# A change to a kernel

A Trainium2 kernel in Tile for eight cores. Each change is traced through the code before it is run; then its result is given, and at the end why.

## The inputs

From the reference program:

~~~python
kernel_name = 'mk_seq_postln_d1_jaxref_r4_711e97'
~~~

The reference program's inputs, by name, type and shape, before any split over the cores:

~~~text
L0_attn_x: bfloat16 [2, 2048, 256]
L0_attn_Wq: bfloat16 [256, 512]
L0_attn_Wk: bfloat16 [256, 512]
L0_attn_Wv: bfloat16 [256, 256]
L0_attn_Wo: bfloat16 [256, 256]
L0_attn_lambda_q1: bfloat16 [16]
L0_attn_lambda_k1: bfloat16 [16]
L0_attn_lambda_q2: bfloat16 [16]
L0_attn_lambda_k2: bfloat16 [16]
L0_attn_gamma: bfloat16 [256]
L0_attn_beta: bfloat16 [256]
L0_ffn_rn_g: bfloat16 [256]
L0_ffn_rn_b: bfloat16 [256]
L0_ffn_router_w: bfloat16 [8, 256]
L0_ffn_router_b: bfloat16 [8]
L0_ffn_ln_g: bfloat16 [8, 256]
L0_ffn_ln_b: bfloat16 [8, 256]
L0_ffn_w1: bfloat16 [8, 256, 1024]
L0_ffn_b1: bfloat16 [8, 1024]
L0_ffn_w2: bfloat16 [8, 1024, 256]
L0_ffn_b2: bfloat16 [8, 256]
~~~

## The kernel

This version passes the check below.

~~~python
import math
import numpy as np
import concourse.bass as bass
import concourse.tile as tile
from concourse import mybir
F32 = mybir.dt.float32
BF = mybir.dt.bfloat16
I32 = mybir.dt.int32
U32 = mybir.dt.uint32
ALU = mybir.AluOpType
ACT = mybir.ActivationFunctionType
AX = mybir.AxisListType
PSUM = bass.MemoryType.PSUM
N_CORES = 8
B, S, D, H, E, I = 2, 2048, 256, 16, 8, 1024
HD = 16
QN = 512
NB = 4
KT = 16
CH = 3
EPS = 1e-5
LAMBDA_INIT = 0.8 - 0.6 * math.exp(-0.3 * 11)
def input_shard_spec():
    return {"L0_attn_x": ("core_a", None, None)}
def kernel(tc: tile.TileContext, ins: dict, outs: list) -> None:
    nc = tc.nc
    x = ins["L0_attn_x"]
    out = outs[0]
    g = {k.replace("L0_attn_", "").replace("L0_ffn_", ""): v for k, v in ins.items()}
    mask_np = np.zeros((128, 2), np.float32)
    for p in range(128):
        mask_np[p, (p // 16) % 2] = 1.0
    mask_d = nc.inline_tensor(mask_np, name="mask_c")
    sel_np = np.zeros((E, E, 128), np.float32)
    for e in range(E):
        sel_np[e, e, :] = 1.0 / 256.0
    sel_d = nc.inline_tensor(sel_np, name="sel_c")
    iota_d = nc.inline_tensor(np.tile(np.arange(8, dtype=np.float32), (128, 1)), name="iota_c")
    from contextlib import ExitStack
    with ExitStack() as st:
        cp = st.enter_context(tc.tile_pool(name="const", bufs=1))
        wp = st.enter_context(tc.tile_pool(name="work", bufs=2))
        pp = st.enter_context(tc.tile_pool(name="probs", bufs=4))
        psb = st.enter_context(tc.tile_pool(name="psb", bufs=2, space=PSUM))
        psa = st.enter_context(tc.tile_pool(name="psa", bufs=1, space=PSUM))
        psm = st.enter_context(tc.tile_pool(name="psm", bufs=1, space=PSUM))
        def big(nm):
            return psb.tile([128, CH * 512], F32, name=nm, tag="big")
        def misc(shape, dt=F32, nm="misc"):
            return psm.tile(shape, dt, name=nm, tag="misc")
        pid = nc.sync.partition_id()
        xg = []
        for j in range(4):
            t = cp.tile([128, 4, D], BF, name=f"xg{j}")
            off = ((pid + j) % 4) * 512
            nc.sync.dma_start(out=t[:], in_=x[0, bass.ds(off, 512), :].rearrange("(t p) d -> p t d", p=128))
            xg.append(t)
        identf = cp.tile([128, 128], F32, name="identf")
        nc.gpsimd.memset(identf[:], 0.0)
        nc.gpsimd.affine_select(out=identf[:], in_=identf[:], pattern=[[-1, 128]], compare_op=ALU.not_equal, fill=1.0, base=0, channel_multiplier=1)
        ident = cp.tile([128, 128], BF, name="ident")
        nc.vector.tensor_copy(out=ident[:], in_=identf[:])
        V = [cp.tile([128, 4, H, HD + 1], BF, name=f"v{j}") for j in range(4)]
        for j in range(4):
            nc.gpsimd.memset(V[j][:], 1.0)
        ones = cp.tile([128, 128], BF, name="ones")
        nc.gpsimd.memset(ones[:], 1.0)
        nhalf = cp.tile([128, 2], F32, name="nhalf")
        nc.gpsimd.memset(nhalf[:], -0.5)
        econ = cp.tile([128, 1], F32, name="econ")
        nc.gpsimd.memset(econ[:], math.e)
        mask = cp.tile([128, 2], F32, name="mask")
        nc.scalar.dma_start(out=mask[:], in_=mask_d[:, :])
        def load_w(nm, cols, eng):
            t = cp.tile([128, 2, cols], BF, name="w_" + nm)
            eng.dma_start(out=t[:], in_=g[nm][:, :].rearrange("(k p) c -> p k c", p=128))
            return t
        wq = load_w("Wq", 512, nc.scalar)
        wk = load_w("Wk", 512, nc.scalar)
        wv = load_w("Wv", 256, nc.scalar)
        wo = load_w("Wo", 256, nc.gpsimd)
        lam_in = cp.tile([128, 4, HD], BF, name="lam_in")
        for i, nm in enumerate(["lambda_q1", "lambda_k1", "lambda_q2", "lambda_k2"]):
            nc.gpsimd.dma_start(out=lam_in[:, i, :], in_=g[nm][None, :].broadcast_to([128, HD]))
        gam = cp.tile([128, D], BF, name="gam")
        nc.gpsimd.dma_start(out=gam[:], in_=g["gamma"][None, :].broadcast_to([128, D]))
        bet = cp.tile([128, D], BF, name="bet")
        nc.gpsimd.dma_start(out=bet[:], in_=g["beta"][None, :].broadcast_to([128, D]))
        rb = cp.tile([128, E], BF, name="rb")
        nc.gpsimd.dma_start(out=rb[:], in_=g["router_b"][None, :].broadcast_to([128, E]))
        iota = cp.tile([128, 8], F32, name="iota")
        nc.gpsimd.dma_start(out=iota[:], in_=iota_d[:, :])
        prm = cp.tile([32, D], BF, name="prm")
        nc.gpsimd.memset(prm[:], 0.0)
        nc.gpsimd.dma_start(out=prm[0:8, :], in_=g["ln_g"][:, :])
        nc.gpsimd.dma_start(out=prm[8:16, :], in_=g["ln_b"][:, :])
        nc.gpsimd.dma_start(out=prm[16:24, :], in_=g["router_w"][:, :])
        nc.gpsimd.dma_start(out=prm[24:25, :], in_=g["rn_g"][None, :])
        nc.gpsimd.dma_start(out=prm[25:26, :], in_=g["rn_b"][None, :])
        b1 = cp.tile([E, I], BF, name="b1")
        nc.gpsimd.dma_start(out=b1[:], in_=g["b1"][:, :])
        sel = cp.tile([E, E, 128], BF, name="sel")
        nc.gpsimd.dma_start(out=sel[:], in_=sel_d[:, :, :])
        b2 = cp.tile([E, D], BF, name="b2")
        nc.gpsimd.dma_start(out=b2[:], in_=g["b2"][:, :])
        w1 = []
        w2 = []
        for e in range(E):
            t = cp.tile([128, 2, I], BF, name=f"w1_{e}")
            nc.sync.dma_start(out=t[:], in_=g["w1"][e].rearrange("(k p) c -> p k c", p=128))
            w1.append(t)
        for e in range(E):
            t = cp.tile([128, 8, D], BF, name=f"w2_{e}")
            nc.sync.dma_start(out=t[:], in_=g["w2"][e].rearrange("(i p) d -> p i d", p=128))
            w2.append(t)
        xT = [cp.tile([128, 2, 512], BF, name=f"xT{j}") for j in range(4)]
        KTt = [[cp.tile([128, 512], BF, name=f"kt{m}_{j}") for j in range(4)] for m in range(4)]
        QZ = [cp.tile([128, 2, QN], BF, name=f"qz{m}") for m in range(4)]
        def transpose_x(j, split=False):
            ps = misc([128, 2, 512], BF, "xt_ps")
            for t in range(4):
                for k in range(2):
                    nc.tensor.transpose(ps[:, k, t * 128:(t + 1) * 128], xg[j][:, t, k * 128:(k + 1) * 128], ident[:])
            nc.vector.tensor_copy(out=xT[j][:], in_=ps[:])
        def q_mm(ps, m, c0, c1):
            for k in range(2):
                nc.tensor.matmul(ps, lhsT=wq[:, k, m * 128:(m + 1) * 128], rhs=xT[0][:, k, c0:c1], start=(k == 0), stop=(k == 1))
        def q_proj(m, c0, c1, ps):
            q_mm(ps, m, c0, c1)
            for s in range(2):
                nc.vector.tensor_scalar(out=QZ[m][:, s, c0:c1], in0=ps, scalar1=mask[:, s:s + 1], scalar2=None, op0=ALU.mult)
        def k_proj(ps, m, j, eng=None):
            for k in range(2):
                nc.tensor.matmul(ps, lhsT=wk[:, k, m * 128:(m + 1) * 128], rhs=xT[j][:, k, :], start=(k == 0), stop=(k == 1))
            if eng is None:
                nc.vector.tensor_copy(out=KTt[m][j][:], in_=ps)
            else:
                nc.scalar.copy(out=KTt[m][j][:], in_=ps)
        def v_proj(ps, j, h, act=False):
            for t in range(2):
                for k in range(2):
                    nc.tensor.matmul(ps[:, t * 256:(t + 1) * 256], lhsT=xT[j][:, k, (2 * h + t) * 128:(2 * h + t + 1) * 128], rhs=wv[:, k, :],
                                     start=(k == 0 and t == 0), stop=(k == 1), skip_group_check=True)
            dst = V[j][:, 2 * h:2 * h + 2, :, 0:HD]
            src = ps.rearrange("p (t h d) -> p t h d", t=2, h=H)
            if act:
                nc.scalar.copy(out=dst, in_=src)
            else:
                nc.vector.tensor_copy(out=dst, in_=src)
        transpose_x(0)
        q_proj(0, 0, 128, psa.tile([128, 512], F32, name="acc")[:, 0:128])
        k_proj(big("k0_ps")[:, 0:512], 0, 0, eng="act")
        def startup_piece(ci, ps):
            if ci == 0:
                v_proj(ps, 0, 0)
                transpose_x(1)
            elif ci == 1:
                v_proj(ps, 0, 1)
            elif ci == 2:
                k_proj(ps, 0, 1)
                transpose_x(2)
            elif ci == 3:
                v_proj(ps, 1, 0)
            elif ci == 4:
                v_proj(ps, 1, 1)
            elif ci == 5:
                k_proj(ps, 0, 2)
                transpose_x(3)
            elif ci == 6:
                v_proj(ps, 2, 0)
            elif ci == 7:
                v_proj(ps, 2, 1)
            elif ci == 8:
                k_proj(ps, 0, 3)
            elif ci == 9:
                v_proj(ps, 3, 0)
            elif ci == 10:
                v_proj(ps, 3, 1)
            elif ci == 11:
                q_proj(0, 128, 512, ps[:, 0:384])
            elif ci == 12:
                q_proj(1, 0, 512, ps)
        prod = wp.tile([128, 2, HD], F32, name="lprod")
        lsum = wp.tile([128, 2], F32, name="lsum")
        nlam = cp.tile([128, 1], F32, name="nlam")
        lv = lam_in[:].rearrange("p (a b) d -> p a b d", a=2)
        nc.vector.tensor_tensor(out=prod[:], in0=lv[:, :, 0, :], in1=lv[:, :, 1, :], op=ALU.mult)
        nc.vector.tensor_reduce(out=lsum[:], in_=prod[:], axis=AX.X, op=ALU.add)
        nc.scalar.activation(out=lsum[:], in_=lsum[:], func=ACT.Exp)
        nc.vector.tensor_tensor(out=nlam[:], in0=lsum[:, 1:2], in1=lsum[:, 0:1], op=ALU.subtract)
        nc.vector.tensor_scalar(out=nlam[:], in0=nlam[:], scalar1=-LAMBDA_INIT, scalar2=None, op0=ALU.add)
        prmT = cp.tile([128, 2, 32], F32, name="prmT")
        dgb = cp.tile([128, 2, E], F32, name="dgb")
        rwT = cp.tile([128, 2, E], F32, name="rwT")
        rbias = cp.tile([128, E], F32, name="rbias")
        def prep_params():
            ps = misc([128, 2, 32], BF, "prm_ps")
            for k in range(2):
                nc.tensor.transpose(ps[:, k, :], prm[:, k * 128:(k + 1) * 128], ident[0:32, 0:32])
            nc.vector.tensor_copy(out=prmT[:], in_=ps[:])
            nc.vector.tensor_tensor(out=dgb[:], in0=prmT[:, :, 8:16], in1=prmT[:, :, 0:8], op=ALU.subtract)
            nc.vector.tensor_scalar(out=dgb[:], in0=dgb[:], scalar1=1.0 / 256.0, scalar2=None, op0=ALU.mult)
            for k in range(2):
                nc.vector.tensor_scalar(out=rwT[:, k, :], in0=prmT[:, k, 16:24], scalar1=prmT[:, k, 24:25], scalar2=None, op0=ALU.mult)
            ps = misc([128, E], F32, "rb_ps")
            for k in range(2):
                bb = wp.tile([128, 128], F32, name="rnb_b")
                nc.vector.tensor_scalar(out=bb[:], in0=ones[:], scalar1=prmT[:, k, 25:26], scalar2=None, op0=ALU.mult)
                nc.tensor.matmul(ps[:], lhsT=bb[:], rhs=prmT[:, k, 16:24], start=(k == 0), stop=(k == 1))
            nc.vector.tensor_tensor(out=rbias[:], in0=ps[:], in1=rb[:], op=ALU.add)
            for b in range(NB):
                nc.gpsimd.tensor_tensor(out=xb[:, b, :], in0=xg[0][:, b, :], in1=bet[:], op=ALU.add)
        xb = cp.tile([128, NB, D], F32, name="xb")
        def prep_w1(e, h):
            ps = misc([128, 512], F32, "beta_ps")
            for k in range(2):
                bb = wp.tile([128, 128], BF, name="dgb_b")
                nc.vector.tensor_scalar(out=bb[:], in0=ones[:], scalar1=dgb[:, k, e:e + 1], scalar2=None, op0=ALU.mult)
                nc.tensor.matmul(ps[:], lhsT=bb[:], rhs=w1[e][:, k, h * 512:(h + 1) * 512], start=(k == 0), stop=False)
            nc.tensor.matmul(ps[:], lhsT=sel[:, e, :], rhs=b1[:, h * 512:(h + 1) * 512], start=False, stop=True)
            for k in range(2):
                sl = w1[e][:, k, h * 512:(h + 1) * 512]
                nc.vector.scalar_tensor_tensor(out=sl, in0=sl, scalar=prmT[:, k, e:e + 1], in1=ps[:], op0=ALU.mult, op1=ALU.add)
        def rsqrt(v, n):
            y = wp.tile([128, n], F32, name=f"rs_o{n}")
            nc.gpsimd.tensor_tensor(out=y[:], in0=v, in1=nhalf[:, 0:n], op=ALU.pow)
            return y[:]
        def stats(src):
            s6 = wp.tile([128, 6], F32, name="bn6")
            mv = wp.tile([128, 2], F32, name="bn2")
            nc.vector.bn_stats(out=s6[:], in_=src)
            nc.vector.bn_aggr(out=mv[:], in_=s6[:])
            return mv
        asb = [cp.tile([128, D], BF, name=f"asb{b}") for b in range(NB)]
        def finalize(b, m, acc):
            av = acc[:, 0:136].rearrange("p (u c) -> p u c", u=8)
            rec = wp.tile([128, 4, 2], F32, name="rec")
            nc.vector.reciprocal(out=rec[:].rearrange("p a b -> p (a b)"), in_=av[:, :, HD])
            nc.vector.tensor_scalar(out=rec[:, :, 1], in0=rec[:, :, 1], scalar1=nlam[:, 0:1], scalar2=None, op0=ALU.mult)
            tmp = wp.tile([128, 4, 2, HD], F32, name="atmp")
            nc.vector.tensor_tensor(out=tmp[:].rearrange("p a b d -> p (a b) d"), in0=av[:, :, 0:HD],
                                    in1=rec[:].rearrange("p a b -> p (a b)").unsqueeze(2).broadcast_to([128, 8, HD]), op=ALU.mult)
            nc.vector.tensor_tensor(out=asb[b][:, m * 64:(m + 1) * 64].rearrange("p (a d) -> p a d", a=4),
                                    in0=tmp[:, :, 0, :], in1=tmp[:, :, 1, :], op=ALU.add)
        xnT = [cp.tile([128, 2, 128], BF, name=f"xnT{b}") for b in range(NB)]
        comb = [cp.tile([128, E], F32, name=f"comb{b}") for b in range(NB)]
        yac = [cp.tile([128, D], F32, name=f"yac{b}") for b in range(NB)]
        hG = [cp.tile([128, 64, 128], BF, name=f"hG{b}") for b in range(1)]
        yout = [cp.tile([128, D], BF, name=f"yout{b}") for b in range(NB)]
        every = [cp.tile([128, N_CORES, D], BF, name=f"every{b}") for b in range(NB)]
        def post(b):
            ps = misc([128, 2, 128], BF, "at_ps")
            for k in range(2):
                nc.tensor.transpose(ps[:, k, :], asb[b][:, k * 128:(k + 1) * 128], ident[:])
            aT = wp.tile([128, 2, 128], BF, name="aT")
            nc.vector.tensor_copy(out=aT[:], in_=ps[:])
            ps = misc([128, D], F32, "wo_ps")
            for k in range(2):
                nc.tensor.matmul(ps[:], lhsT=aT[:, k, :], rhs=wo[:, k, :], start=(k == 0), stop=(k == 1))
            mv = stats(ps[:])
            ve = wp.tile([128, 1], F32, name="ve")
            nc.vector.tensor_scalar(out=ve[:], in0=mv[:, 1:2], scalar1=EPS, scalar2=None, op0=ALU.add)
            r = rsqrt(ve[:], 1)
            t = wp.tile([128, D], F32, name="ln_t")
            nc.vector.scalar_tensor_tensor(out=t[:], in0=ps[:], scalar=mv[:, 0:1], in1=gam[:], op0=ALU.subtract, op1=ALU.mult)
            y = wp.tile([128, D], F32, name="ln_y")
            nc.vector.scalar_tensor_tensor(out=y[:], in0=t[:], scalar=r, in1=xb[:, b, :], op0=ALU.mult, op1=ALU.add)
            mv = stats(y[:])
            vv = wp.tile([128, 2], F32, name="vv")
            nc.vector.tensor_scalar(out=vv[:, 0:1], in0=mv[:, 1:2], scalar1=1.0 + EPS, scalar2=EPS * EPS, op0=ALU.mult, op1=ALU.add)
            nc.vector.tensor_scalar(out=vv[:, 1:2], in0=mv[:, 1:2], scalar1=EPS, scalar2=None, op0=ALU.add)
            r = rsqrt(vv[:], 2)
            xn = wp.tile([128, D], F32, name="xn")
            nc.vector.tensor_scalar(out=xn[:], in0=y[:], scalar1=mv[:, 0:1], scalar2=r[:, 0:1], op0=ALU.subtract, op1=ALU.mult)
            hid = wp.tile([128, D], F32, name="hid")
            nc.gpsimd.tensor_scalar(out=hid[:], in0=y[:], scalar1=mv[:, 0:1], scalar2=r[:, 1:2], op0=ALU.subtract, op1=ALU.mult)
            ps = misc([128, 2, 128], F32, "xn_ps")
            for k in range(2):
                nc.tensor.transpose(ps[:, k, :], xn[:, k * 128:(k + 1) * 128], identf[:])
            nc.vector.tensor_scalar(out=xnT[b][:], in0=ps[:], scalar1=1.0, scalar2=None, op0=ALU.add)
            xnf = wp.tile([128, 2, 128], F32, name="xnf")
            nc.vector.tensor_copy(out=xnf[:], in_=ps[:])
            ps = misc([128, E], F32, "lg_ps")
            for k in range(2):
                nc.tensor.matmul(ps[:], lhsT=xnf[:, k, :], rhs=rwT[:, k, :], start=(k == 0), stop=(k == 1))
            lg = wp.tile([128, E], F32, name="lg")
            nc.vector.tensor_tensor(out=lg[:], in0=ps[:], in1=rbias[:], op=ALU.add)
            mx = wp.tile([128, 8], F32, name="mx")
            nc.vector.max(out=mx[:], in_=lg[:])
            ix = wp.tile([128, 8], U32, name="ix")
            nc.vector.max_index(out=ix[:], in_max=mx[:], in_values=lg[:])
            ixf = wp.tile([128, 8], F32, name="ixf")
            nc.vector.tensor_copy(out=ixf[:], in_=ix[:])
            ww = wp.tile([128, 2], F32, name="ww")
            nc.vector.tensor_tensor(out=ww[:, 1:2], in0=mx[:, 1:2], in1=mx[:, 0:1], op=ALU.subtract)
            nc.gpsimd.tensor_tensor(out=ww[:, 1:2], in0=econ[:], in1=ww[:, 1:2], op=ALU.pow)
            nc.vector.tensor_scalar(out=ww[:, 0:1], in0=ww[:, 1:2], scalar1=1.0, scalar2=None, op0=ALU.add)
            nc.vector.reciprocal(out=ww[:, 0:1], in_=ww[:, 0:1])
            nc.vector.tensor_tensor(out=ww[:, 1:2], in0=ww[:, 1:2], in1=ww[:, 0:1], op=ALU.mult)
            c2 = wp.tile([128, 8], F32, name="c2")
            nc.vector.tensor_scalar(out=comb[b][:], in0=iota[:], scalar1=ixf[:, 0:1], scalar2=ww[:, 0:1], op0=ALU.is_equal, op1=ALU.mult)
            nc.vector.tensor_scalar(out=c2[:], in0=iota[:], scalar1=ixf[:, 1:2], scalar2=ww[:, 1:2], op0=ALU.is_equal, op1=ALU.mult)
            nc.vector.tensor_tensor(out=comb[b][:], in0=comb[b][:], in1=c2[:], op=ALU.add)
            cb = wp.tile([128, E], BF, name="cb")
            nc.vector.tensor_copy(out=cb[:], in_=comb[b][:])
            ps = misc([E, 128], BF, "ct_ps")
            nc.tensor.transpose(ps[:], cb[:], ident[:])
            cT = wp.tile([E, 128], BF, name="cT")
            nc.vector.tensor_copy(out=cT[:], in_=ps[:])
            ps = misc([128, D], F32, "b2_ps")
            nc.tensor.matmul(ps[:], lhsT=cT[:], rhs=b2[:], start=True, stop=True)
            nc.vector.tensor_tensor(out=yac[b][:], in0=ps[:], in1=hid[:], op=ALU.add)
        def ffn1_chunk(b, c0):
            G = hG[0]
            c1 = min(64, c0 + 4 * CH)
            ps = big("g1_ps")
            for c in range(c0, c1):
                e, i = divmod(c, 8)
                for k in range(2):
                    nc.tensor.matmul(ps[:, (c - c0) * 128:(c - c0 + 1) * 128], lhsT=w1[e][:, k, i * 128:(i + 1) * 128],
                                     rhs=xnT[b][:, k, :], start=(k == 0 and (c - c0) % 4 == 0), stop=(k == 1), skip_group_check=True)
            nc.scalar.activation(out=G[:, c0:c1, :].rearrange("p c t -> p (c t)"), in_=ps[:, 0:(c1 - c0) * 128], func=ACT.Gelu)
            return c1
        def ffn1(b):
            c = 0
            while c < 64:
                c = ffn1_chunk(b, c)
        g2ps = {}
        def ffn2(b, e, half, alt=False):
            G = hG[0]
            if half == 0:
                g2ps[b, e] = psa.tile([128, 512], F32, name="acc")[:, 0:D] if alt else misc([128, D], F32, "g2_ps")[:]
            ps = g2ps[b, e]
            for i in range(4 * half, 4 * half + 4):
                nc.tensor.matmul(ps, lhsT=G[:, e * 8 + i, :], rhs=w2[e][:, i, :], start=(i == 0), stop=(i == 7))
            if half == 1:
                nc.vector.scalar_tensor_tensor(out=yac[b][:], in0=ps, scalar=comb[b][:, e:e + 1], in1=yac[b][:], op0=ALU.mult, op1=ALU.add)
        from concourse.kernels.custom_comms.mesh import tile_mesh_allgather_device
        of = out[:, :, :].rearrange("n s d -> (n s) d").rearrange("(r b p) d -> p r b d", p=128, b=NB)
        def final(b):
            mv = stats(yac[b][:])
            ve = wp.tile([128, 1], F32, name="ve2")
            nc.vector.tensor_scalar(out=ve[:], in0=mv[:, 1:2], scalar1=EPS, scalar2=None, op0=ALU.add)
            r = rsqrt(ve[:], 1)
            nc.vector.tensor_scalar(out=yout[b][:], in0=yac[b][:], scalar1=mv[:, 0:1], scalar2=r, op0=ALU.subtract, op1=ALU.mult)
            tile_mesh_allgather_device(tc, every[b][:], yout[b][:], "R p f -> S p R f", replica_groups=[list(range(N_CORES))])
            nc.sync.dma_start(out=of[:, :, b, :], in_=every[b][:])
        banks = [(b, m, kp, hh) for b in range(NB) for m in range(4) for kp in range(KT // 2) for hh in range(4)]
        NST = 32
        chunks = [banks[i:i + 2] for i in range(0, NST, 2)] + [banks[i:i + CH] for i in range(NST, len(banks), CH)]
        accs = {}
        def qk(ci):
            ps = big("s_ps")
            for r in range(2):
                for j, (b, m, kp, hh) in enumerate(chunks[ci]):
                    kt = 2 * kp + r
                    rows = slice(32 * hh, 32 * hh + 32)
                    nc.tensor.matmul(ps[:, j * 512 + r * 256:j * 512 + r * 256 + 256],
                                     lhsT=KTt[m][kt // 4][rows, (kt % 4) * 128:(kt % 4 + 1) * 128],
                                     rhs=QZ[m][rows, :, b * 128:(b + 1) * 128], start=(r == 0), stop=True, skip_group_check=True)
            if ci * 2 < NST:
                startup_piece(ci, ps[:, 1024:1536])
            return ps
        def exp(ci, ps):
            n = len(chunks[ci]) * 512
            p = pp.tile([128, CH * 512], BF, name="p_sb")
            nc.scalar.activation(out=p[:, 0:n], in_=ps[:, 0:n], func=ACT.Exp, scale=0.25)
            return p
        def av(ci, p):
            for j, (b, m, kp, hh) in enumerate(chunks[ci]):
                if (b, m) not in accs:
                    accs[(b, m)] = psa.tile([128, 512], F32, name="acc")
                acc = accs[(b, m)]
                h = m * 4 + hh
                for r in range(2):
                    kt = 2 * kp + r
                    for s in range(2):
                        u = 2 * hh + s
                        o = j * 512 + r * 256 + s * 128
                        nc.tensor.matmul(acc[:, u * 17:(u + 1) * 17], lhsT=p[:, o:o + 128],
                                         rhs=V[kt // 4][:, kt % 4, h, :], start=(kt == 0 and u == 0), stop=(kt == KT - 1), skip_group_check=True)
                if kp == KT // 2 - 1 and hh == 3:
                    finalize(b, m, acc)
        work = {}
        def at(ci, fn, *a):
            work.setdefault(ci, []).append((fn, a))
        def k_late(m, j):
            k_proj(misc([128, 512], F32, "k_ps")[:], m, j)
        def q_late(m):
            q_proj(m, 0, 512, misc([128, 512], F32, "q_ps")[:])
        n0 = NST // 2
        gl = 32.0 / CH
        for j in range(4):
            at(9 + j, k_late, 1, j)
        for m in range(2, 4):
            base = n0 + int((m - 2) * gl)
            at(base + 1, q_late, m)
            for j in range(4):
                at(base + 2 + 2 * j, k_late, m, j)
        at(n0 + 10, prep_params)
        for e in range(E):
            for h in range(2):
                at(n0 + 18 + (e * 2 + h) * 3 // 2, prep_w1, e, h)
        for b in range(NB - 1):
            base = n0 + int(((b + 1) * 4 - 1) * gl) + 3
            at(base, post, b)
            at(base + 12, ffn1, b)
            for e in range(E):
                at(base + 14 + 2 * e, ffn2, b, e, 0)
                at(base + 15 + 2 * e, ffn2, b, e, 1)
            at(base + 16 + 2 * E, final, b)
        n = len(chunks)
        pend = []
        s_ps = qk(0)
        for ci in range(n):
            p = exp(ci, s_ps)
            if ci + 1 < n:
                s_ps = qk(ci + 1)
            pend.append((ci, p))
            if len(pend) > 1:
                av(*pend.pop(0))
            for fn, a in work.get(ci, []):
                fn(*a)
        for pr in pend:
            av(*pr)
        b = NB - 1
        post(b)
        c, done = 0, 0
        while c < 64:
            c = ffn1_chunk(b, c)
            while done < (c - 12) // 8 or (c == 64 and done < E):
                ffn2(b, done, 0, alt=done % 2 == 1)
                ffn2(b, done, 1)
                done += 1
        final(b)
~~~

## The check

Each version is built for the chip and then run in the instruction-level simulator with its race detector on. The run must end, and the outputs must be finite and agree with the reference within bounds. A version can fail by a data race, a semaphore race, a deadlock, NaN or inf, wrong values, a read of memory that it has not written, or a refusal by the build. The simulator fills memory that was never written with NaN and refuses most reads of bytes that still belong to an earlier tile. Tile gives a tile its slot at its first write; tiles of one tag take their slots in the order in which the code first writes them, while other ready work may be reordered; a deadlock over slots is found when the kernel is built. The race detector takes semaphore waits and drains, with what follows from them, as order. Queue order serves between TensorE's matmuls and transposes, except in the row-tile case below; on another engine it does not order a compute instruction's write after an earlier compute instruction's read, whatever the distance. It also counts as data races, when nothing orders them, two engines on one PSUM bank and 32-partition quadrant, reads included; two matmuls from different row tiles of one tiling mode into one bank and quadrant; and two Pool instructions in which different Q7 cores both read or both write the same 16 partitions, the cores being counted from each operand's start partition. A wait on an engine's compute instruction covers its earlier compute instructions. Most reads of SBUF or PSUM bytes last written under another tensor's name are refused, padding included.

## Change 1, to the kernel above

~~~diff
--- before.py
+++ after.py
@@ -35,6 +35,10 @@
     for e in range(E):
         sel_np[e, e, :] = 1.0 / 256.0
     sel_d = nc.inline_tensor(sel_np, name="sel_c")
+    ind_np = np.zeros((128, 8), np.float32)
+    for p in range(128):
+        ind_np[p, p // 16] = 1.0
+    ind_d = nc.inline_tensor(ind_np, name="ind_c")
     iota_d = nc.inline_tensor(np.tile(np.arange(8, dtype=np.float32), (128, 1)), name="iota_c")
     from contextlib import ExitStack
     with ExitStack() as st:
@@ -44,6 +48,9 @@
         psb = st.enter_context(tc.tile_pool(name="psb", bufs=2, space=PSUM))
         psa = st.enter_context(tc.tile_pool(name="psa", bufs=1, space=PSUM))
         psm = st.enter_context(tc.tile_pool(name="psm", bufs=1, space=PSUM))
+        early = ExitStack()
+        ep = early.enter_context(tc.tile_pool(name="early", bufs=1))
+        ew = early.enter_context(tc.tile_pool(name="earlyw", bufs=2))
         def big(nm):
             return psb.tile([128, CH * 512], F32, name=nm, tag="big")
         def misc(shape, dt=F32, nm="misc"):
@@ -51,7 +58,7 @@
         pid = nc.sync.partition_id()
         xg = []
         for j in range(4):
-            t = cp.tile([128, 4, D], BF, name=f"xg{j}")
+            t = ep.tile([128, 4, D], BF, name=f"xg{j}")
             off = ((pid + j) % 4) * 512
             nc.sync.dma_start(out=t[:], in_=x[0, bass.ds(off, 512), :].rearrange("(t p) d -> p t d", p=128))
             xg.append(t)
@@ -62,7 +69,7 @@
         nc.vector.tensor_copy(out=ident[:], in_=identf[:])
         V = [cp.tile([128, 4, H, HD + 1], BF, name=f"v{j}") for j in range(4)]
         for j in range(4):
-            nc.gpsimd.memset(V[j][:], 1.0)
+            nc.gpsimd.memset(V[j][:, :, :, HD:HD + 1], 1.0)
         ones = cp.tile([128, 128], BF, name="ones")
         nc.gpsimd.memset(ones[:], 1.0)
         nhalf = cp.tile([128, 2], F32, name="nhalf")
@@ -71,38 +78,40 @@
         nc.gpsimd.memset(econ[:], math.e)
         mask = cp.tile([128, 2], F32, name="mask")
         nc.scalar.dma_start(out=mask[:], in_=mask_d[:, :])
-        def load_w(nm, cols, eng):
-            t = cp.tile([128, 2, cols], BF, name="w_" + nm)
+        def load_w(nm, cols, eng, pool):
+            t = pool.tile([128, 2, cols], BF, name="w_" + nm)
             eng.dma_start(out=t[:], in_=g[nm][:, :].rearrange("(k p) c -> p k c", p=128))
             return t
-        wq = load_w("Wq", 512, nc.scalar)
-        wk = load_w("Wk", 512, nc.scalar)
-        wv = load_w("Wv", 256, nc.scalar)
-        wo = load_w("Wo", 256, nc.gpsimd)
+        wk = load_w("Wk", 512, nc.scalar, ep)
+        wq = load_w("Wq", 512, nc.scalar, ep)
+        wv = load_w("Wv", 256, nc.scalar, ep)
         lam_in = cp.tile([128, 4, HD], BF, name="lam_in")
         for i, nm in enumerate(["lambda_q1", "lambda_k1", "lambda_q2", "lambda_k2"]):
-            nc.gpsimd.dma_start(out=lam_in[:, i, :], in_=g[nm][None, :].broadcast_to([128, HD]))
-        gam = cp.tile([128, D], BF, name="gam")
-        nc.gpsimd.dma_start(out=gam[:], in_=g["gamma"][None, :].broadcast_to([128, D]))
+            nc.sync.dma_start(out=lam_in[:, i, :], in_=g[nm][None, :].broadcast_to([128, HD]))
+        ind = cp.tile([128, 8], BF, name="ind")
+        nc.gpsimd.dma_start(out=ind[:], in_=ind_d[:, :])
         bet = cp.tile([128, D], BF, name="bet")
-        nc.gpsimd.dma_start(out=bet[:], in_=g["beta"][None, :].broadcast_to([128, D]))
-        rb = cp.tile([128, E], BF, name="rb")
-        nc.gpsimd.dma_start(out=rb[:], in_=g["router_b"][None, :].broadcast_to([128, E]))
-        iota = cp.tile([128, 8], F32, name="iota")
-        nc.gpsimd.dma_start(out=iota[:], in_=iota_d[:, :])
+        nc.sync.dma_start(out=bet[:], in_=g["beta"][None, :].broadcast_to([128, D]))
         prm = cp.tile([32, D], BF, name="prm")
         nc.gpsimd.memset(prm[:], 0.0)
-        nc.gpsimd.dma_start(out=prm[0:8, :], in_=g["ln_g"][:, :])
-        nc.gpsimd.dma_start(out=prm[8:16, :], in_=g["ln_b"][:, :])
-        nc.gpsimd.dma_start(out=prm[16:24, :], in_=g["router_w"][:, :])
-        nc.gpsimd.dma_start(out=prm[24:25, :], in_=g["rn_g"][None, :])
-        nc.gpsimd.dma_start(out=prm[25:26, :], in_=g["rn_b"][None, :])
+        nc.sync.dma_start(out=prm[0:8, :], in_=g["ln_g"][:, :])
+        nc.sync.dma_start(out=prm[8:16, :], in_=g["ln_b"][:, :])
+        nc.sync.dma_start(out=prm[16:24, :], in_=g["router_w"][:, :])
+        nc.sync.dma_start(out=prm[24:25, :], in_=g["rn_g"][None, :])
+        nc.sync.dma_start(out=prm[25:26, :], in_=g["rn_b"][None, :])
+        gam = cp.tile([128, D], BF, name="gam")
+        nc.sync.dma_start(out=gam[:], in_=g["gamma"][None, :].broadcast_to([128, D]))
+        rb = cp.tile([128, E], BF, name="rb")
+        nc.sync.dma_start(out=rb[:], in_=g["router_b"][None, :].broadcast_to([128, E]))
+        wo = load_w("Wo", 256, nc.sync, cp)
+        iota = cp.tile([128, 8], F32, name="iota")
+        nc.sync.dma_start(out=iota[:], in_=iota_d[:, :])
         b1 = cp.tile([E, I], BF, name="b1")
-        nc.gpsimd.dma_start(out=b1[:], in_=g["b1"][:, :])
+        nc.sync.dma_start(out=b1[:], in_=g["b1"][:, :])
         sel = cp.tile([E, E, 128], BF, name="sel")
         nc.gpsimd.dma_start(out=sel[:], in_=sel_d[:, :, :])
         b2 = cp.tile([E, D], BF, name="b2")
-        nc.gpsimd.dma_start(out=b2[:], in_=g["b2"][:, :])
+        nc.sync.dma_start(out=b2[:], in_=g["b2"][:, :])
         w1 = []
         w2 = []
         for e in range(E):
@@ -113,7 +122,8 @@
             t = cp.tile([128, 8, D], BF, name=f"w2_{e}")
             nc.sync.dma_start(out=t[:], in_=g["w2"][e].rearrange("(i p) d -> p i d", p=128))
             w2.append(t)
-        xT = [cp.tile([128, 2, 512], BF, name=f"xT{j}") for j in range(4)]
+        xT = [ep.tile([128, 2, 512], BF, name=f"xT{j}") for j in range(4)]
+        xb = cp.tile([128, NB, D], F32, name="xb")
         KTt = [[cp.tile([128, 512], BF, name=f"kt{m}_{j}") for j in range(4)] for m in range(4)]
         QZ = [cp.tile([128, 2, QN], BF, name=f"qz{m}") for m in range(4)]
         def transpose_x(j, split=False):
@@ -147,9 +157,11 @@
                 nc.scalar.copy(out=dst, in_=src)
             else:
                 nc.vector.tensor_copy(out=dst, in_=src)
+        ET = mybir.EngineType
+        st.enter_context(tc.manual_schedule(engines={ET.PE, ET.Activation, ET.DVE}))
         transpose_x(0)
+        k_proj(big("k0_ps")[:, 0:512], 0, 0, eng="act")
         q_proj(0, 0, 128, psa.tile([128, 512], F32, name="acc")[:, 0:128])
-        k_proj(big("k0_ps")[:, 0:512], 0, 0, eng="act")
         def startup_piece(ci, ps):
             if ci == 0:
                 v_proj(ps, 0, 0)
@@ -180,15 +192,16 @@
                 q_proj(0, 128, 512, ps[:, 0:384])
             elif ci == 12:
                 q_proj(1, 0, 512, ps)
-        prod = wp.tile([128, 2, HD], F32, name="lprod")
-        lsum = wp.tile([128, 2], F32, name="lsum")
         nlam = cp.tile([128, 1], F32, name="nlam")
-        lv = lam_in[:].rearrange("p (a b) d -> p a b d", a=2)
-        nc.vector.tensor_tensor(out=prod[:], in0=lv[:, :, 0, :], in1=lv[:, :, 1, :], op=ALU.mult)
-        nc.vector.tensor_reduce(out=lsum[:], in_=prod[:], axis=AX.X, op=ALU.add)
-        nc.scalar.activation(out=lsum[:], in_=lsum[:], func=ACT.Exp)
-        nc.vector.tensor_tensor(out=nlam[:], in0=lsum[:, 1:2], in1=lsum[:, 0:1], op=ALU.subtract)
-        nc.vector.tensor_scalar(out=nlam[:], in0=nlam[:], scalar1=-LAMBDA_INIT, scalar2=None, op0=ALU.add)
+        def lam_fn():
+            prod = wp.tile([128, 2, HD], F32, name="lprod")
+            lsum = wp.tile([128, 2], F32, name="lsum")
+            lv = lam_in[:].rearrange("p (a b) d -> p a b d", a=2)
+            nc.vector.tensor_tensor(out=prod[:], in0=lv[:, :, 0, :], in1=lv[:, :, 1, :], op=ALU.mult)
+            nc.vector.tensor_reduce(out=lsum[:], in_=prod[:], axis=AX.X, op=ALU.add)
+            nc.scalar.activation(out=lsum[:], in_=lsum[:], func=ACT.Exp)
+            nc.vector.tensor_tensor(out=nlam[:], in0=lsum[:, 1:2], in1=lsum[:, 0:1], op=ALU.subtract)
+            nc.vector.tensor_scalar(out=nlam[:], in0=nlam[:], scalar1=-LAMBDA_INIT, scalar2=None, op0=ALU.add)
         prmT = cp.tile([128, 2, 32], F32, name="prmT")
         dgb = cp.tile([128, 2, E], F32, name="dgb")
         rwT = cp.tile([128, 2, E], F32, name="rwT")
@@ -210,7 +223,6 @@
             nc.vector.tensor_tensor(out=rbias[:], in0=ps[:], in1=rb[:], op=ALU.add)
             for b in range(NB):
                 nc.gpsimd.tensor_tensor(out=xb[:, b, :], in0=xg[0][:, b, :], in1=bet[:], op=ALU.add)
-        xb = cp.tile([128, NB, D], F32, name="xb")
         def prep_w1(e, h):
             ps = misc([128, 512], F32, "beta_ps")
             for k in range(2):
@@ -242,18 +254,95 @@
                                     in1=rec[:].rearrange("p a b -> p (a b)").unsqueeze(2).broadcast_to([128, 8, HD]), op=ALU.mult)
             nc.vector.tensor_tensor(out=asb[b][:, m * 64:(m + 1) * 64].rearrange("p (a d) -> p a d", a=4),
                                     in0=tmp[:, :, 0, :], in1=tmp[:, :, 1, :], op=ALU.add)
-        xnT = [cp.tile([128, 2, 128], BF, name=f"xnT{b}") for b in range(NB)]
+        GROUPS = [(0, 1), (2,), (3,)]
+        GOF = {0: (0, 0), 1: (0, 1), 2: (1, 0), 3: (2, 0)}
+        xnT = [cp.tile([128, 2, 128 * len(gr)], BF, name=f"xnT{i}") for i, gr in enumerate(GROUPS)]
         comb = [cp.tile([128, E], F32, name=f"comb{b}") for b in range(NB)]
         yac = [cp.tile([128, D], F32, name=f"yac{b}") for b in range(NB)]
-        hG = [cp.tile([128, 64, 128], BF, name=f"hG{b}") for b in range(1)]
         yout = [cp.tile([128, D], BF, name=f"yout{b}") for b in range(NB)]
-        every = [cp.tile([128, N_CORES, D], BF, name=f"every{b}") for b in range(NB)]
-        def post(b):
+        aslow = [cp.tile([128, D], BF, name=f"aslow{b}") for b in range(NB)]
+        for b in range(NB):
+            nc.gpsimd.memset(aslow[b][:], 0.0)
+        red = cp.tile([8, 4, 8], F32, name="red")
+        flag = cp.tile([128, 1], I32, name="flag")
+        LIM = (4.0 * 60.0) ** 2
+        def g_sq(m, j):
+            ps = misc([8, 512], F32, "sq_ps")
+            if j < 4:
+                sq = ew.tile([128, 512], BF, name="ksq")
+                nc.gpsimd.tensor_tensor(out=sq[:], in0=KTt[m][j][:], in1=KTt[m][j][:], op=ALU.mult)
+                nc.tensor.matmul(ps[:], lhsT=ind[:], rhs=sq[:], start=True, stop=True)
+            else:
+                for s in range(2):
+                    sq = ew.tile([128, 512], BF, name="ksq")
+                    nc.gpsimd.tensor_tensor(out=sq[:], in0=QZ[m][:, s, :], in1=QZ[m][:, s, :], op=ALU.mult)
+                    nc.tensor.matmul(ps[:], lhsT=ind[:], rhs=sq[:], start=(s == 0), stop=(s == 1))
+            nc.vector.tensor_reduce(out=red[:, m, j:j + 1], in_=ps[:], axis=AX.X, op=ALU.max)
+        def g_flag():
+            bd = wp.tile([8, 4], F32, name="g_bd")
+            nc.vector.tensor_reduce(out=bd[:], in_=red[:, :, 0:4], axis=AX.X, op=ALU.max)
+            nc.vector.tensor_tensor(out=bd[:], in0=bd[:], in1=red[:, :, 4], op=ALU.mult)
+            nc.vector.tensor_scalar(out=bd[:], in0=bd[:], scalar1=LIM, scalar2=None, op0=ALU.is_le)
+            ok = wp.tile([8, 1], F32, name="g_ok")
+            nc.vector.tensor_reduce(out=ok[:], in_=bd[:], axis=AX.X, op=ALU.min)
+            nc.vector.tensor_scalar(out=ok[:], in0=ok[:], scalar1=-1.0, scalar2=1.0, op0=ALU.mult, op1=ALU.add)
+            un = wp.tile([8, 128], BF, name="g_un")
+            nc.vector.tensor_scalar(out=un[:], in0=ones[0:8, :], scalar1=ok[:, 0:1], scalar2=None, op0=ALU.mult)
+            ps = misc([128, 1], F32, "fl_ps")
+            nc.tensor.matmul(ps[:], lhsT=un[:], rhs=ones[0:8, 0:1], start=True, stop=True)
+            nc.vector.tensor_copy(out=flag[:], in_=ps[:])
+        def slow_head(b, m, hh, s, t0):
+            rows = slice(32 * hh, 32 * hh + 32)
+            h = m * 4 + hh
+            ps = big("sl_ps")
+            qs = QZ[m][rows, s, b * 128:(b + 1) * 128]
+            mx = wp.tile([128, 4], F32, name="sl_mx")
+            for j in range(4):
+                nc.tensor.matmul(ps[:, 0:512], lhsT=qs, rhs=KTt[m][j][rows, :], start=True, stop=True)
+                nc.vector.tensor_reduce(out=mx[:, j:j + 1], in_=ps[:, 0:512], axis=AX.X, op=ALU.max)
+            nm = wp.tile([128, 1], F32, name="sl_nm")
+            nc.vector.tensor_reduce(out=nm[:], in_=mx[:], axis=AX.X, op=ALU.max)
+            nc.vector.tensor_scalar(out=nm[:], in0=nm[:], scalar1=-0.25, scalar2=None, op0=ALU.mult)
+            o = ps[:, 1024:1024 + HD + 1]
+            for j in range(4):
+                nc.tensor.matmul(ps[:, 0:512], lhsT=qs, rhs=KTt[m][j][rows, :], start=True, stop=True)
+                p = wp.tile([128, 512], BF, name="sl_p")
+                nc.scalar.activation(out=p[:], in_=ps[:, 0:512], func=ACT.Exp, scale=0.25, bias=nm[:, 0:1])
+                pt = misc([128, 512], BF, "sl_pt")
+                for t in range(4):
+                    nc.tensor.transpose(pt[:, t * 128:(t + 1) * 128], p[:, t * 128:(t + 1) * 128], ident[:])
+                pT = wp.tile([128, 512], BF, name="sl_pT")
+                nc.vector.tensor_copy(out=pT[:], in_=pt[:])
+                for t in range(4):
+                    nc.tensor.matmul(o, lhsT=pT[:, t * 128:(t + 1) * 128], rhs=V[j][:, t, h, :], start=(j == 0 and t == 0), stop=(j == 3 and t == 3))
+            r = wp.tile([128, 1], F32, name="sl_r")
+            nc.vector.reciprocal(out=r[:], in_=ps[:, 1024 + HD:1024 + HD + 1])
+            if s == 0:
+                nc.vector.tensor_scalar(out=t0[:], in0=ps[:, 1024:1024 + HD], scalar1=r[:, 0:1], scalar2=None, op0=ALU.mult)
+            else:
+                nc.vector.tensor_scalar(out=r[:], in0=r[:], scalar1=nlam[:, 0:1], scalar2=None, op0=ALU.mult)
+                nc.vector.scalar_tensor_tensor(out=aslow[b][:, h * HD:(h + 1) * HD], in0=ps[:, 1024:1024 + HD], scalar=r[:, 0:1], in1=t0[:],
+                                               op0=ALU.mult, op1=ALU.add)
+        def g_if():
+            fv = nc.values_load(flag[0:1, 0:1], engines=[ET.PE, ET.Activation, ET.DVE])
+            with tc.If(fv > 0):
+                for b in range(NB):
+                    for m in range(4):
+                        for hh in range(4):
+                            t0 = wp.tile([128, HD], F32, name="sl_t0")
+                            for s in range(2):
+                                slow_head(b, m, hh, s, t0)
+        T = {}
+        def p0(b):
+            nc.vector.copy_predicated(out=asb[b][:], mask=flag[:].broadcast_to([128, D]), data=aslow[b][:])
             ps = misc([128, 2, 128], BF, "at_ps")
             for k in range(2):
                 nc.tensor.transpose(ps[:, k, :], asb[b][:, k * 128:(k + 1) * 128], ident[:])
             aT = wp.tile([128, 2, 128], BF, name="aT")
             nc.vector.tensor_copy(out=aT[:], in_=ps[:])
+            T[b] = [aT]
+        def p1(b):
+            aT, = T[b]
             ps = misc([128, D], F32, "wo_ps")
             for k in range(2):
                 nc.tensor.matmul(ps[:], lhsT=aT[:, k, :], rhs=wo[:, k, :], start=(k == 0), stop=(k == 1))
@@ -274,12 +363,19 @@
             nc.vector.tensor_scalar(out=xn[:], in0=y[:], scalar1=mv[:, 0:1], scalar2=r[:, 0:1], op0=ALU.subtract, op1=ALU.mult)
             hid = wp.tile([128, D], F32, name="hid")
             nc.gpsimd.tensor_scalar(out=hid[:], in0=y[:], scalar1=mv[:, 0:1], scalar2=r[:, 1:2], op0=ALU.subtract, op1=ALU.mult)
+            T[b] = [xn, hid]
+        def p2(b):
+            xn, hid = T[b]
+            gi, go = GOF[b]
             ps = misc([128, 2, 128], F32, "xn_ps")
             for k in range(2):
                 nc.tensor.transpose(ps[:, k, :], xn[:, k * 128:(k + 1) * 128], identf[:])
-            nc.vector.tensor_scalar(out=xnT[b][:], in0=ps[:], scalar1=1.0, scalar2=None, op0=ALU.add)
+            nc.vector.tensor_scalar(out=xnT[gi][:, :, go * 128:(go + 1) * 128], in0=ps[:], scalar1=1.0, scalar2=None, op0=ALU.add)
             xnf = wp.tile([128, 2, 128], F32, name="xnf")
             nc.vector.tensor_copy(out=xnf[:], in_=ps[:])
+            T[b] = [xnf, hid]
+        def p3(b):
+            xnf, hid = T[b]
             ps = misc([128, E], F32, "lg_ps")
             for k in range(2):
                 nc.tensor.matmul(ps[:], lhsT=xnf[:, k, :], rhs=rwT[:, k, :], start=(k == 0), stop=(k == 1))
@@ -287,13 +383,16 @@
             nc.vector.tensor_tensor(out=lg[:], in0=ps[:], in1=rbias[:], op=ALU.add)
             mx = wp.tile([128, 8], F32, name="mx")
             nc.vector.max(out=mx[:], in_=lg[:])
+            ww = wp.tile([128, 2], F32, name="ww")
+            nc.vector.tensor_tensor(out=ww[:, 1:2], in0=mx[:, 1:2], in1=mx[:, 0:1], op=ALU.subtract)
+            nc.gpsimd.tensor_tensor(out=ww[:, 1:2], in0=econ[:], in1=ww[:, 1:2], op=ALU.pow)
             ix = wp.tile([128, 8], U32, name="ix")
             nc.vector.max_index(out=ix[:], in_max=mx[:], in_values=lg[:])
             ixf = wp.tile([128, 8], F32, name="ixf")
             nc.vector.tensor_copy(out=ixf[:], in_=ix[:])
-            ww = wp.tile([128, 2], F32, name="ww")
-            nc.vector.tensor_tensor(out=ww[:, 1:2], in0=mx[:, 1:2], in1=mx[:, 0:1], op=ALU.subtract)
-            nc.gpsimd.tensor_tensor(out=ww[:, 1:2], in0=econ[:], in1=ww[:, 1:2], op=ALU.pow)
+            T[b] = [hid, ww, ixf]
+        def p4(b):
+            hid, ww, ixf = T[b]
             nc.vector.tensor_scalar(out=ww[:, 0:1], in0=ww[:, 1:2], scalar1=1.0, scalar2=None, op0=ALU.add)
             nc.vector.reciprocal(out=ww[:, 0:1], in_=ww[:, 0:1])
             nc.vector.tensor_tensor(out=ww[:, 1:2], in0=ww[:, 1:2], in1=ww[:, 0:1], op=ALU.mult)
@@ -303,36 +402,56 @@
             nc.vector.tensor_tensor(out=comb[b][:], in0=comb[b][:], in1=c2[:], op=ALU.add)
             cb = wp.tile([128, E], BF, name="cb")
             nc.vector.tensor_copy(out=cb[:], in_=comb[b][:])
+            T[b] = [hid, cb]
+        def p5(b):
+            hid, cb = T[b]
             ps = misc([E, 128], BF, "ct_ps")
             nc.tensor.transpose(ps[:], cb[:], ident[:])
             cT = wp.tile([E, 128], BF, name="cT")
             nc.vector.tensor_copy(out=cT[:], in_=ps[:])
+            T[b] = [hid, cT]
+        def p6(b):
+            hid, cT = T[b]
             ps = misc([128, D], F32, "b2_ps")
             nc.tensor.matmul(ps[:], lhsT=cT[:], rhs=b2[:], start=True, stop=True)
             nc.vector.tensor_tensor(out=yac[b][:], in0=ps[:], in1=hid[:], op=ALU.add)
-        def ffn1_chunk(b, c0):
-            G = hG[0]
-            c1 = min(64, c0 + 4 * CH)
+        POST = [(p0, 0), (p1, 1), (p2, 5), (p3, 6), (p4, 8), (p5, 9), (p6, 10)]
+        hg = {}
+        def g1(gi, c0):
+            w = 128 * len(GROUPS[gi])
+            per = CH * 512 // w
+            pb = 512 // w
+            c1 = min(64, c0 + per)
+            if gi == 0 and c0 == 0:
+                early.close()
+                hg["pool"] = st.enter_context(tc.tile_pool(name="hgp", bufs=1))
+                hg[0] = hg["pool"].tile([128, 64, 256], BF, name="hG", tag="hG")
+            if gi == 1 and c0 == 0:
+                hg[1] = hg[2] = hg["pool"].tile([128, 64, 256], BF, name="hG2", tag="hG")
+            G = hg[gi][:, :, 0:256] if gi == 0 else hg[gi][:].rearrange("p c (u t) -> p (c u) t", u=2)[:, (gi - 1) * 64:gi * 64, :]
             ps = big("g1_ps")
             for c in range(c0, c1):
                 e, i = divmod(c, 8)
                 for k in range(2):
-                    nc.tensor.matmul(ps[:, (c - c0) * 128:(c - c0 + 1) * 128], lhsT=w1[e][:, k, i * 128:(i + 1) * 128],
-                                     rhs=xnT[b][:, k, :], start=(k == 0 and (c - c0) % 4 == 0), stop=(k == 1), skip_group_check=True)
-            nc.scalar.activation(out=G[:, c0:c1, :].rearrange("p c t -> p (c t)"), in_=ps[:, 0:(c1 - c0) * 128], func=ACT.Gelu)
+                    nc.tensor.matmul(ps[:, (c - c0) * w:(c - c0 + 1) * w], lhsT=w1[e][:, k, i * 128:(i + 1) * 128],
+                                     rhs=xnT[gi][:, k, :], start=(k == 0 and (c - c0) % pb == 0), stop=(k == 1), skip_group_check=True)
+            nc.scalar.activation(out=G[:, c0:c1, :].rearrange("p c t -> p (c t)"), in_=ps[:, 0:(c1 - c0) * w], func=ACT.Gelu)
             return c1
-        def ffn1(b):
+        def g1_all(gi):
             c = 0
             while c < 64:
-                c = ffn1_chunk(b, c)
+                c = g1(gi, c)
         g2ps = {}
-        def ffn2(b, e, half, alt=False):
-            G = hG[0]
+        def g2(b, e, half, alt=False):
+            gi, go = GOF[b]
+            G = hg[gi]
             if half == 0:
                 g2ps[b, e] = psa.tile([128, 512], F32, name="acc")[:, 0:D] if alt else misc([128, D], F32, "g2_ps")[:]
             ps = g2ps[b, e]
             for i in range(4 * half, 4 * half + 4):
-                nc.tensor.matmul(ps, lhsT=G[:, e * 8 + i, :], rhs=w2[e][:, i, :], start=(i == 0), stop=(i == 7))
+                c = e * 8 + i
+                lh = G[:, c, go * 128:(go + 1) * 128] if gi == 0 else G[:].rearrange("p c (u t) -> p (c u) t", u=2)[:, (gi - 1) * 64 + c, :]
+                nc.tensor.matmul(ps, lhsT=lh, rhs=w2[e][:, i, :], start=(i == 0), stop=(i == 7))
             if half == 1:
                 nc.vector.scalar_tensor_tensor(out=yac[b][:], in0=ps, scalar=comb[b][:, e:e + 1], in1=yac[b][:], op0=ALU.mult, op1=ALU.add)
         from concourse.kernels.custom_comms.mesh import tile_mesh_allgather_device
@@ -343,8 +462,9 @@
             nc.vector.tensor_scalar(out=ve[:], in0=mv[:, 1:2], scalar1=EPS, scalar2=None, op0=ALU.add)
             r = rsqrt(ve[:], 1)
             nc.vector.tensor_scalar(out=yout[b][:], in0=yac[b][:], scalar1=mv[:, 0:1], scalar2=r, op0=ALU.subtract, op1=ALU.mult)
-            tile_mesh_allgather_device(tc, every[b][:], yout[b][:], "R p f -> S p R f", replica_groups=[list(range(N_CORES))])
-            nc.sync.dma_start(out=of[:, :, b, :], in_=every[b][:])
+            ev = wp.tile([128, N_CORES, D], BF, name="every")
+            tile_mesh_allgather_device(tc, ev[:], yout[b][:], "R p f -> S p R f", replica_groups=[list(range(N_CORES))])
+            nc.sync.dma_start(out=of[:, :, b, :], in_=ev[:])
         banks = [(b, m, kp, hh) for b in range(NB) for m in range(4) for kp in range(KT // 2) for hh in range(4)]
         NST = 32
         chunks = [banks[i:i + 2] for i in range(0, NST, 2)] + [banks[i:i + CH] for i in range(NST, len(banks), CH)]
@@ -389,26 +509,33 @@
         def q_late(m):
             q_proj(m, 0, 512, misc([128, 512], F32, "q_ps")[:])
         n0 = NST // 2
-        gl = 32.0 / CH
+        at(12, lam_fn)
         for j in range(4):
             at(9 + j, k_late, 1, j)
         for m in range(2, 4):
-            base = n0 + int((m - 2) * gl)
+            base = n0 + int((m - 2) * 32 / CH)
             at(base + 1, q_late, m)
             for j in range(4):
                 at(base + 2 + 2 * j, k_late, m, j)
-        at(n0 + 10, prep_params)
+        for i in range(20):
+            at(14 + (i * 7) // 5, g_sq, i // 5, i % 5)
+        at(43, g_flag)
+        at(45, g_if)
+        at(26, prep_params)
         for e in range(E):
             for h in range(2):
-                at(n0 + 18 + (e * 2 + h) * 3 // 2, prep_w1, e, h)
+                at(46 + (e * 2 + h) * 2, prep_w1, e, h)
+        def fin_ci(b):
+            return n0 + -(-((b + 1) * 128 - NST) // CH) + 1
         for b in range(NB - 1):
-            base = n0 + int(((b + 1) * 4 - 1) * gl) + 3
-            at(base, post, b)
-            at(base + 12, ffn1, b)
-            for e in range(E):
-                at(base + 14 + 2 * e, ffn2, b, e, 0)
-                at(base + 15 + 2 * e, ffn2, b, e, 1)
-            at(base + 16 + 2 * E, final, b)
+            for fn, d in POST:
+                at(fin_ci(b) + d, fn, b)
+        at(fin_ci(1) + 7, g1_all, 0)
+        for e in range(E):
+            for h in range(4):
+                at(fin_ci(1) + 8 + e * 4 + h, g2, h // 2, e, h % 2)
+        at(fin_ci(1) + 12 + 32, final, 0)
+        at(fin_ci(1) + 14 + 32, final, 1)
         n = len(chunks)
         pend = []
         s_ps = qk(0)
@@ -419,17 +546,47 @@
             pend.append((ci, p))
             if len(pend) > 1:
                 av(*pend.pop(0))
-            for fn, a in work.get(ci, []):
+            for fn, a in work.pop(ci, []):
                 fn(*a)
+        L = NB - 1
+        c = g1(1, 0)
         for pr in pend:
             av(*pr)
-        b = NB - 1
-        post(b)
-        c, done = 0, 0
+        for ci in sorted(work):
+            for fn, a in work[ci]:
+                fn(*a)
+        c = g1(1, c)
+        p0(L)
+        c = g1(1, c)
+        p1(L)
         while c < 64:
-            c = ffn1_chunk(b, c)
-            while done < (c - 12) // 8 or (c == 64 and done < E):
-                ffn2(b, done, 0, alt=done % 2 == 1)
-                ffn2(b, done, 1)
-                done += 1
-        final(b)
+            c = g1(1, c)
+        g2(2, 0, 0, alt=True)
+        g2(2, 0, 1)
+        g2(2, 1, 0)
+        g2(2, 1, 1)
+        p2(L)
+        c = g1(2, 0)
+        p3(L)
+        p4(L)
+        c = g1(2, c)
+        g2(2, 2, 0, alt=True)
+        g2(2, 2, 1)
+        p5(L)
+        g2(2, 3, 0, alt=True)
+        g2(2, 3, 1)
+        p6(L)
+        jobs = [(2, e) for e in range(4, E)] + [(L, e) for e in range(E)]
+        i = 0
+        while jobs or c < 64:
+            if c < 64:
+                c = g1(2, c)
+            for _ in range(2):
+                if jobs and (jobs[0][0] == 2 or jobs[0][1] * 8 + 8 <= c - 12 or c == 64):
+                    b, e = jobs.pop(0)
+                    g2(b, e, 0, alt=i % 2 == 1)
+                    g2(b, e, 1)
+                    i += 1
+                    if (b, e) == (2, E - 1):
+                        final(2)
+        final(L)
~~~

### Trace

1. The diff, in order.
   - `ind_np`/`ind_d`: new constant [128, 8].
   - Pools `early` (bufs=1) and `earlyw` (bufs=2) open after the PSUM pools. `xg`, `wq`, `wk`, `wv` and `xT` move into `early`.
   - The V memset shrinks to column HD.
   - Loads are moved to other queues and reordered; `xb` is created earlier.
   - `manual_schedule` covers PE, Activation and DVE. The startup `k_proj` now precedes `q_proj`.
   - `lam_fn` becomes deferred work.
   - `GROUPS`/`GOF`: blocks 0 and 1 share one FFN pass of width 256. `xnT` is resized.
   - `aslow`, `red`, `flag`, `g_sq`, `g_flag`, `slow_head` and `g_if` are new. They use tags `misc` and `big`.
   - `post` splits into `p0`..`p6`, with state in `T[b]`.
   - `g1`/`g2` replace `ffn1_chunk`/`ffn2`. hG comes from a pool opened after `early.close()`.
   - `every` becomes a rotating `wp` tile.
   - The work table and the tail are rewritten.

2. V. The memset now covers `V[j][:, :, :, HD:HD + 1]`. `v_proj` for h=0,1 writes `2*h:2*h+2, :, 0:HD`, so all four t-blocks get columns 0..15 and column 16 gets the 1.0. Block j=3 is filled by pieces 9 and 10. `av` takes kp=6 (kt=12) first from chunk 12. No unwritten byte is read.

3. Startup order. Chunks 0..15 hold two banks each, so kp = ci//2. `qk(4)` reads KTt[0][1], made by piece 2; `qk(8)` reads KTt[0][2], piece 5; `qk(12)` reads KTt[0][3], piece 8. Each piece comes earlier in program order. m=1 starts at chunk 16. Its keys come from work 9..12 and its Q from piece 12. m=2 starts in chunk 26, with keys from work 18, 20, 22 and 24. m=3 starts in chunk 37, with Q from 27 and keys 28..34. `lam_fn` at 12 comes before the first `finalize`, in chunk 15. These close.

4. Norm check. `at(14 + (i * 7) // 5, g_sq, i // 5, i % 5)`: i=0 at 14; i=4 at 19 (QZ[0], finished by piece 11); i=10 at 28 (KTt[2][0] from 18); i=15 at 35 (KTt[3] complete at 34); i=19 at 40. `red[:, m, 0:5]` is therefore fully written before `g_flag` at 43, and columns 5..7 are never read. `ps` is [8, 512] fp32, one bank. GpSimd reads only SBUF here (KTt, QZ). `flag` holds 1 minus the minimum of the comparisons and comes through a ones matmul to all 128 partitions. It is written before `g_if` at 45 and before `p0(0)` at 49.

5. The slow branch. Does `slow_head` mix row tiles in one bank? The scores go to bank 0 of `ps` from one `rows` slice only. The value product goes to bank 2 with full rows. Each tile is read by DVE before its slot is reused. One `big` slot is held by the pending `s_ps`, and the other serves each `sl_ps` in turn. The `misc` tile `sl_pt` is consumed by the copy within each j. No cycle arises, and the branch leaves `aslow` unused when the flag is 0. `aslow` was memset in any case, so `copy_predicated` reads written bytes.

6. SBUF. `early` holds 8+2+2+1+8 = 21 KiB and `earlyw` 2 KiB; both go before hG (64×256×2 = 32 KiB) opens. `every` drops from 16 to 8 KiB. A rough total with hG lies near 190 KiB, below about 208. The last reads of `xg` are in `prep_params` (26) and the last of `wk` and `xT` at 34, all before 99. This closes.

7. The numbers of the work table. `banks` has 128 entries per b. `fin_ci(1)` = 16 + ceil(224/3) + 1 = 16 + 75 + 1 = 92. `POST` for b=1 gives p0 92, p1 93, p2 97, p3 98, p4 100, p5 101, p6 102. `g1_all(0)` is at 99, after p2(1), so `xnT[0]` has both halves. `at(fin_ci(1) + 8 + e * 4 + h, g2, h // 2, e, h % 2)` gives 100: g2(0,0,0); 101: g2(0,0,1); 102: g2(1,0,0); 103: g2(1,0,1); a middle trip, e=4, 116..119; last, e=7, 128..131. `fin_ci(2)` = 16+118+1 = 135, so p0(2) does not overlap g2.

8. Does another `misc` tile fall between the halves of one g2? `g2ps[b, e] = psa.tile(...) if alt else misc(...)`; the scheduled calls pass three arguments, so alt is False and the tile is `misc`, in `psm` with `bufs=1`. At ci=100 g2(0,0,0) writes it with four matmuls. It stays live until half 1's matmuls and the `scalar_tensor_tensor` that reads it.
   At ci=101 the list order is insertion order, and the `POST` loop ran before the g2 loop. So p5(1) comes first: `ps = misc([E, 128], BF, "ct_ps")` followed by `nc.tensor.transpose(ps[:], cb[:], ident[:])`. After it comes g2(0,0,1).

9. The resulting waits. The transpose into `ct_ps` needs the only `misc` slot. That slot frees after the last accessor of `g2ps[0, 0]`, a DVE instruction that needs the half-1 matmuls. Those matmuls stand behind the transpose on PE. Could the half-1 matmuls be moved ahead? They are ready work, and a free scheduler might move them. However, `st.enter_context(tc.manual_schedule(engines={ET.PE, ET.Activation, ET.DVE}))` is entered before all of this and stays open, and it names PE. By its name and arguments it keeps the written order on those engines; its body is not printed. With the order kept, the cycle is complete: transpose → slot → DVE read → half-1 matmuls → transpose.

10. Did the earlier schedule have this overlap? There post(0) was at 51, ffn2 for b=0 ran at 65..80, and post(1) was at 16+int(7·10.67)+3 = 93. The `prep_w1` calls ran at 34..56. No `misc` tile came between two halves, and nothing pinned PE order. The overlap is new: g2 begins at +8 while p5 and p6 are at +9 and +10. At 102, p6(1) precedes g2(1,0,0), and the previous tile was closed at 101, so only ci=101 collides.

11. The tail. `g2(2, 0, 0, alt=True)` uses `acc` after the last `finalize`. Each later g2 pair is adjacent, with no `misc` tile between. hG2 reuses the tag after g2 of group 0 ended at 131, and `g1(1, 0)` is written after chunk 175. Groups 1 and 2 use separate 64-column-block halves of that tile. Nothing else turns up.

12. Weighing. Data order, space and initialisation hold. The one fault is the single `misc` slot held from ci 100 across p5(1) at ci 101 with PE order fixed. It does not depend on timing, and the build meets it when it allocates slots. The forecast is a deadlock; the remaining doubt is whether the manual schedule really keeps PE in written order.

Verdict before the run: it deadlocks (chance of passing: 10 in 100).

### Result

The version deadlocked.

~~~text
concourse.bass_interp.DeadlockException: Deadlock detected!
Tile sl_ps_1489 (needed by I-1487, BassTileConditionalBlock from kernel.py::328) is waiting for a slot of tag 'big' of pool 'psb' (bufs=2); only 1 of that tag's slots is held (by s_ps_1463), but this control-flow block can't start until as many are free as its body uses.
If the tiles on a line above must be live at the same time, raise bufs= for their tag or give some of them another tag.
Core 0, ins I-10833, InstActivation from kernel.py::487 deadlocked waiting for instruction I-1487, BassTileConditionalBlock from kernel.py::328 to start in instruction I-10833
Core 0, ins I-10835, InstMatmult from kernel.py::478 deadlocked waiting for instruction I-10761, InstMatmult from kernel.py::301 to start in instruction I-10835
Core 0, ins I-10835, InstMatmult from kernel.py::478 deadlocked waiting for instruction I-1487, BassTileConditionalBlock from kernel.py::328 to start in instruction I-10835
Core 0, ins I-10836, InstMatmult from kernel.py::478 deadlocked waiting for instruction I-10761, InstMatmult from kernel.py::301 to start in instruction I-10836
Core 0, ins I-10836, InstMatmult from kernel.py::478 deadlocked waiting for instruction I-10835, InstMatmult from kernel.py::478 to start in instruction I-10836
Core 0, ins I-10837, InstMatmult from kernel.py::478 deadlocked waiting for instruction I-10836, InstMatmult from kernel.py::478 to start in instruction I-10837
Core 0, ins I-10838, InstMatmult from kernel.py::478 deadlocked waiting fo
~~~

## Trying a fix

The message says that the If block, which uses tag `big` for `sl_ps`, cannot start while `s_ps_1463` holds one of two slots. Each `slow_head` calls `big("sl_ps")`, so the body uses both. At ci 45 the loop runs `exp(45)`, then `qk(46)`, then `at(45, g_if)`. The tile of `qk(46)` is freed only by `exp(46)`, written after the block: a cycle. Step 5 wrongly let one slot suffice. With its body as written the block must start with both slots free; between `exp` and `qk` they are, and `misc` is free too. The `misc` cycle of steps 8 and 9 also stands in the code: at ci 101 `ct_ps` precedes `g2(0, 0, 1)`. Starting g2 at offset 11, after p6(1) at 102, mends it. The message is cut.

~~~diff
--- before.py
+++ after.py
@@ -521,5 +521,4 @@
             at(14 + (i * 7) // 5, g_sq, i // 5, i % 5)
         at(43, g_flag)
-        at(45, g_if)
         at(26, prep_params)
         for e in range(E):
@@ -534,5 +533,5 @@
         for e in range(E):
             for h in range(4):
-                at(fin_ci(1) + 8 + e * 4 + h, g2, h // 2, e, h % 2)
+                at(fin_ci(1) + 11 + e * 4 + h, g2, h // 2, e, h % 2)
         at(fin_ci(1) + 12 + 32, final, 0)
         at(fin_ci(1) + 14 + 32, final, 1)
@@ -542,4 +541,6 @@
         for ci in range(n):
             p = exp(ci, s_ps)
+            if ci == 45:
+                g_if()
             if ci + 1 < n:
                 s_ps = qk(ci + 1)
~~~

After `exp(45)` no `big` tile awaits a later reader, so the block gets both slots; the flag from 43 is ready and p0(0) follows at 49. The shifted g2 calls run at 103 to 134, between p6(1) at 102 and p0(2) at 135, and `final(0)` stays later at 136. No tile grows. The remaining risk is a fault hidden behind the deadlock, in the closing of `early`, the reused `every` slots or the collectives. Chance of passing: 77 in 100.

The patched version passed the check.

The run confirms the two changes of the patch together, the moved `g_if` and the shifted g2 calls; the patched version was not run on a chip. The patch cures the fault: the block starts when both `big` slots can be free. It gives up issuing `qk(46)` ahead of the block. One `sl_ps` shared by all the `slow_head` calls would be another place to mend. The g2 shift was not tested alone, so no run proves the `misc` cycle of step 9.

## Why change 1 failed

The rule comes from the message: a control-flow block "can't start until as many are free as its body uses". Outside such a block a `big` tile here needs only its own slot free, so `g1_all` at 99 can take `big` tiles in turn while a score tile holds the other. The kernel before the change had no `If`, so no set of slots had to be free at once.

On a chip. The build stops while the instructions are being ordered, so no program exists and nothing reaches a chip.

The trace in hindsight. The outcome was reached by another cause than the one the message reports. Step 5 is where it was lost: "the other serves each `sl_ps` in turn" and "No cycle arises" are false for a body inside an `If`. Step 12's "The one fault is the single `misc` slot" is false for the same reason. Step 4 is inexact about `flag`: the matmul sums over eight partitions, so `flag` counts the rows with a failed comparison; the deadlock does not turn on it.

The collision of steps 8 and 9 recounts correctly, but no run isolates it. The patched version lacks it: g2 starts at 92+11=103, after p6(1) at 102, and ends at 134. Step 9 guessed from its name that `manual_schedule` keeps written order; the Activation wait on the block fits this.

To carry over. When a Tile `If` is placed inside a software-pipelined loop with the engine order fixed, count the slots its body takes from each tag against those held by tiles whose last reader is written after the block; a body that makes a fresh tile per call can need every slot at entry.
